# A change to a kernel

A Trainium2 kernel in raw Bass. Each change is traced through the code before it is run; then its result is given, and at the end why.

## The inputs

The reference program's inputs, by name, type and shape:

~~~text
x: float32 [128, 32, 128]
ctx_1024: float32 [128, 257, 128]
mask_BxSxS2_ik1: int32 [128, 32, 257]
L0_xattn_Wq: float32 [128, 128]
L0_xattn_bq: float32 [128]
L0_xattn_Wk: float32 [128, 128]
L0_xattn_bk: float32 [128]
L0_xattn_Wv: float32 [128, 128]
L0_xattn_bv: float32 [128]
L0_xattn_Wo: float32 [128, 128]
L0_xattn_bo: float32 [128]
L0_attn_w_q: float32 [128, 128]
L0_attn_w_k: float32 [128, 32]
L0_attn_w_v: float32 [128, 32]
L0_attn_w_o: float32 [128, 128]
L0_ffn_Wg: float32 [128, 8]
L0_ffn_W1: float32 [8, 128, 256]
L0_ffn_W2: float32 [8, 256, 128]
~~~

## The kernel

This version passes the check below. Parts that the changes do not touch are left out, as marked.

~~~python
from contextlib import ExitStack
import itertools
import numpy as np
import concourse.bass as bass
from concourse import mybir
F32 = mybir.dt.float32
I32 = mybir.dt.int32
F32R = mybir.dt.float32r
BF16 = mybir.dt.bfloat16
ALU = mybir.AluOpType
ACT = mybir.ActivationFunctionType
AX_X = mybir.AxisListType.X
P = 128
HD = 8
NG = 4
SQ = 32
BT = P // SQ
# ... lines 18 to 24 left out
def shape_constants(B, S):
# ... lines 26 to 29 left out
    out["headmask"] = (((c % 32) // HD)[:, None] == np.arange(4)[None, :]).astype(one)
# ... lines 31 to 41 left out
    out["same_query"] = (c[:, None] % SQ == c[None, :] % SQ).astype(one)
    i, k = np.arange(SORTED), np.arange(SLOTS)
    reset = np.broadcast_to((np.arange(8 * SORTED) % SORTED != 0), (P, 8 * SORTED))
    starts = np.broadcast_to(P * i, (P, SORTED))
    tiles = np.broadcast_to(k, (P, SLOTS))
    token = (DENSE + i)[None, :] * P + c[:, None]
    digit = np.concatenate([np.arange(1, 4) * 4 ** r for r in range(14, -1, -1)])
    digit = np.broadcast_to(digit, (P, digit.size))
    out["sorting"] = np.concatenate([c[:, None] < c[None, :], np.ones((P, P)), starts, tiles, token, digit, reset],
                                    axis=1).astype(one)
    out["rank"] = np.broadcast_to(8.0 - np.arange(8), (P, 8)).astype(one).copy()
    return out
_CONSTS = ["ident", "headmask", "rope", "same_expert", "earlier_tile", "rank", "head16", "same_query", "sorting"]
def perceiver_block(nc, x, ctx_in, mask, Wq, bq, Wk, bk, Wv, bv, Wo, bo,
                    w_q, w_k, w_v, w_o, Wg, W1, W2,
                    c_ident, c_head, c_rope, c_same, c_earlier, c_rank, c_head16, c_query, c_sort, out):
    NB, S, D = x.shape
    S2 = ctx_in.shape[1]
    T = NB * S
    NT = T // P
# ... lines 62 to 65 left out
    assert (D, S, NB % BT, S2 - KC * P, E) == (P, SQ, 0, 1, 8)
# ... lines 67 to 72 left out
    with ExitStack() as ctx:
        def sb(name, shape, dt=F32):
            return ctx.enter_context(nc.sbuf_tensor(name, shape, dt))
        def sem(name):
            return ctx.enter_context(nc.semaphore(name))
        banks01 = [ctx.enter_context(nc.psum_tensor(f"bank{i}", [P, 512], F32)) for i in range(2)]
        EB = ctx.enter_context(nc.psum_tensor("energy", [P, NG, 512], F32))
        banks67 = [ctx.enter_context(nc.psum_tensor(f"bank{i}", [P, 512], F32)) for i in (6, 7)]
        psum = [banks01[0][:, :], banks01[1][:, :]] + [EB[:, k, :] for k in range(NG)] \
            + [banks67[0][:, :], banks67[1][:, :]]
        ident = sb("ident", [P, P])
        headmask = sb("headmask", [P, 4])
        rope = sb("rope", [P, 2, S])
        same = sb("same", [P, P])
        earlier = sb("earlier", [P, P])
# ... lines 88 to 100 left out
        sw_q = sb("sw_q", [P, P])
        sw_k = sb("sw_k", [P, NG * HD])
        sw_v = sb("sw_v", [P, NG * HD])
        sw_vg = sb("sw_vg", [P, NG, NG * HD])
        sw_o = sb("sw_o", [P, P])
        wqk = sb("wqk", [P, 4, P])
        wg_s = sb("wg_s", [P, E])
        X = sb("X", [P, NT, P])
# ... lines 109 to 115 left out
        STAT = sb("STAT", [P, NT, BT, 2, NG])
# ... lines 117 to 121 left out
        XV = sb("XV", [P, 4, 2, P])
        xt = XV[:, :, 0, :]
        KB = sb("KB", [P, 4, BT, NG, SQ])
# ... lines 125 to 134 left out
        def sbc(name, shape, dt=F32):
            return cross.enter_context(nc.sbuf_tensor(name, shape, dt))
        KLT = sbc("KLT", [P, NB])
        KLB = sbc("KLB", [P, NB, 16])
        DIFF = sbc("DIFF", [P, 2, 4, NT, NG])
        MIN = sbc("MIN", [P, 4, NT, NG])
        TOTAL = sbc("TOTAL", [P, 4, NT, NG])
        COEF = sbc("COEF", [P, 2, NT, 4 * NG])
        VLT = sbc("VLT", [P, NT, P])
        OC = sbc("OC", [P, 2, BT * P])
# ... lines 145 to 150 left out
        QB = sbc("QB", [P, 2, BT, 4, SQ])
        PR = sbc("PR", [P, BT, NG, KEYS])
        PT = sbc("PT", [P, 2, 2, NG, KEYS])
# ... lines 154 to 159 left out
        QKR = sb("QKR", [P, 4, 2, P])
        QD = sb("QD", [P, 4, BT, 4, SQ])
        SP = sb("SP", [P, 4, BT, P])
        TQ = sb("TQ", [P, 4, 4, P])
        SX = sb("SX", [P, 4, 16, SQ])
        smx = sb("smx", [P, 4, 16])
# ... lines 166 to 178 left out
        def kilobyte(k):
            return QT[:, k * F:(k + 1) * F] if k < 16 else OT[:, (k - 16) * F:(k - 15) * F] if k < 32 else \
                (KB, QD, SX, SP)[(k - 32) // 8][:, (k % 8) // 2][
                    (slice(None),) + ((slice(2 * (k % 2), 2 * (k % 2) + 2),) if k < 48 or k >= 56 else
                                      (slice(8 * (k % 2), 8 * (k % 2) + 8),))]
# ... lines 184 to 193 left out
        CNT, CUM, FULL = (QKR[:, k, :, :].rearrange("p a t -> p (a t)")[:, 0:E * SORTED]
# ... lines 195 to 203 left out
        OTP = SX
        ELAST = DIFF[:, 1, :, :, :]
        CLAST = xt[:, 0, :]
        CLT = xt[:, 1, :]
# ... lines 208 to 214 left out
        cmp_, GT, EQ, PFX = (QKR[:, k, :, :] for k in range(4))
# ... lines 216 to 230 left out
        KEPT = [[OT[:, e * 512:(e + 1) * 512] for e in range(E)],
                [(KB if e < 4 else QD)[:, e % 4, :, :, :].rearrange("p b h q -> p (b h q)") for e in range(E)],
                [(SX if e < 4 else SP)[:, e % 4, :, :].rearrange("p b k -> p (b k)") for e in range(E)]]
# ... lines 234 to 291 left out
        act_spread = sem("act_spread")
        act_r = sem("act_r")
        pool_clv = sem("pool_clv")
        pool_t1 = sem("pool_t1")
        pe_ra = sem("pe_ra")
        pe_rb = sem("pe_rb")
        dve_otn = sem("dve_otn")
        pe_x1 = sem("pe_x1")
        dve_x1 = sem("dve_x1")
        dve_st1 = sem("dve_st1")
        brow_pe = sem("brow_pe")
        brow_ok = sem("brow_ok")
        n1_std = sem("n1_std")
        n1_rstd = sem("n1_rstd")
        n1_shift = sem("n1_shift")
        a_xn = sem("a_xn")
        a_tr = sem("a_tr")
        a_p = sem("a_p")
        a_v = sem("a_v")
        zero_ok = sem("zero_ok")
        ones_ok = sem("ones_ok")
        a_xt = sem("a_xt")
# ... lines 314 to 320 stand in the diff
        a_ex = sem("a_ex")
        a_sum = sem("a_sum")
        a_inv = sem("a_inv")
        a_pn = sem("a_pn")
        a_pt = sem("a_pt")
        a_sp = sem("a_sp")
        a_o = sem("a_o")
        a_so = sem("a_so")
        a_wo = sem("a_wo")
        a_x2 = sem("a_x2")
        a_st = sem("a_st")
        wqk_ok = sem("wqk_ok")
        n2_std = sem("n2_std")
        n2_rstd = sem("n2_rstd")
        r_xn = sem("r_xn")
        r_tr = sem("r_tr")
        r_xt = sem("r_xt")
        r_xh = sem("r_xh")
        r_xl = sem("r_xl")
        w1_h = sem("w1_h")
        w1_l = sem("w1_l")
        r_lg = sem("r_lg")
# ... lines 343 to 371 left out
        x_tiles = x.rearrange("(i b) s d -> (b s) i d", b=BT)
        out_tiles = out.rearrange("(i b) s d -> (b s) i d", b=BT)
        places = list(range(28, -1, -2))
        def wait_reuse(eng, s, v):
            if not (isinstance(v, int) and v <= 0):
                eng.wait_ge(s, v)
# ... lines 378 to 389 left out
        def pipeline(eng, stages, n, width, lags):
            def step(t, j):
                for lag, body in stages:
                    if not isinstance(t, int) or 0 <= t - lag < n:
                        body(t - lag, (j - lag) % width)
            fill = width * ((lags + width - 1) // width + 1)
            for t in range(fill):
                step(t, t % width)
            if n // width - 1 > fill // width:
                with eng.Fori(fill // width, n // width - 1) as i:
                    for j in range(width):
                        step(i * width + j, j)
            for t in range(max(fill, n - width), n + lags):
                step(t, t % width)
        def mm(o, l, r, start=True, stop=True):
            return nc.tensor.matmul(o, l, r, start=start, stop=stop, skip_group_check=True)
# ... lines 406 to 408 left out
        small_x = [(wk_s, Wk), (headmask, c_head), (head16, c_head16), (query, c_query)]
        small_s = [(sw_q, w_q), (sw_k, w_k), (sw_v, w_v), (same, c_same), (earlier, c_earlier),
# ... lines 411 to 413 left out
        N_S = 16 * (len(small_s) + 1 + NG)
        @block.sync
        def _(sp):
# ... lines 417 to 421 left out
            def load_pair(p, k, first):
                if not first:
                    sp.wait_ge(ev_l, p - 3)
                for e in range(2):
                    for b in range(4):
                        rows = slice(32 * b, 32 * b + 32)
                        sp.dma_start(CX[rows, k, e, :, :],
                                     ctx_in[bass.ds(2 * p + e, 1), 0:KEYS, rows]
# ... lines 430 to 432 left out
                for e in range(2):
                    sp.dma_start(MK[:, k, e, :], mask[bass.ds(2 * p + e, 1), :, 0:KEYS]
                                 .broadcast_to([4, SQ, KEYS])).then_inc(ld_mask[k], 16)
# ... lines 436 to 440 left out
            for g in range(NG):
                sp.dma_start(sw_o[g * 32:(g + 1) * 32, :],
                             w_o.rearrange("(k g d) c -> g k d c", k=NG, g=4)[g]).then_inc(ld_s, 16)
            sp.dma_start(ML[:, :], mask.rearrange("(i b) s k -> (b s) i k", b=BT)[:, :, KEYS],
                         allow_slow_non_contiguous=True).then_inc(ld_ml, 16)
            sp.wait_ge(st_vl, 16)
            for b in range(BT):
                sp.dma_start(VLT[b * SQ:(b + 1) * SQ, :, :],
                             v_last.rearrange("(i b a) c -> b a i c", b=BT, a=1)[b].broadcast_to([SQ, NT, P]))\
                    .then_inc(ld_vl, 16)
            sp.wait_ge(fill_ok, 2)
            sp.dma_start(rows_in.rearrange("(k p) c -> p k c", p=P),
                         fill[:, :].rearrange("p (a c) -> p a c", a=1).broadcast_to([P, SLOTS, ROW]))\
# ... lines 454 to 486 left out
        def _(act):
# ... lines 488 to 499 left out
            def evac_x(u, h):
                act.wait_ge(n0_tr, u + 1)
                wait_reuse(act, n0_q, u - 1)
                nc.scalar.activation(xg[:, h, :], psum[7 if h else 1], ACT.Copy).then_inc(n0_xt, 1)
# ... lines 504 to 526 left out
            def evac_values(i, r):
# ... lines 528 to 530 left out
                nc.scalar.activation(VT[:, k, :], psum[6], ACT.Copy).then_inc(ev_w, 1)
            def exponents(i, r, g):
                p, k, t = pair(i, r)
                act.wait_ge(dve_min, 4 * p + (g + 1))
                for e in range(2):
                    b = 2 * (k % 2) + e
                    nc.scalar.activation(PR[:, b, g, :], EB[:, g, e * KEYS:(e + 1) * KEYS], ACT.Exp,
# ... lines 538 to 541 left out
            def step(i, r):
# ... lines 543 to 548 left out
                for g in range(NG):
# ... lines 550 to 561 left out
            def spread(u, j):
# ... lines 563 to 565 left out
                nc.scalar.activation(SPREAD[:, j, :, :].rearrange("p i (h d) -> p (i h) d", d=HD),
                                     COEF[:, 0, 4 * u:4 * u + 4, :].rearrange("p i (h a) -> p (i h) a", a=1)
                                     .broadcast_to([P, 64, HD]), ACT.Copy).then_inc(act_spread, 1)
            def evac_inverse(u, j):
                act.wait_ge(pe_ra, u + 1)
                wait_reuse(act, pool_t1, u - 1)
                nc.scalar.activation(RTO[:, j, :], psum[6 + j][:, :], ACT.Copy).then_inc(act_r, 1)
# ... lines 573 to 578 left out
            nc.scalar.activation(W1H[:, :, :], w1_s[:, :, :], ACT.Copy).then_inc(w1_h, 1)
# ... lines 580 to 586 left out
            def evac_xv(t, j):
                if static(t) and t == 0:
                    act.wait_ge(a_tr, 1)
                else:
                    act.wait_ge(a_v, t)
                wait_reuse(act, a_o, t - 4)
                parts = slice(0, 1) if static(t) and t == 0 else slice(0, 2)
                nc.scalar.activation(XV[:, j, parts, :],
                                     psum[0][:, 0:2 * P].rearrange("p (a c) -> p a c", a=2)[:, parts, :], ACT.Copy)\
                    .then_inc(a_xt, 1)
            def evac_last_values(t, j):
                if static(t) and t == NT - 1:
                    act.wait_ge(a_v, NT)
                    act.wait_ge(a_o, NT - 4)
                    nc.scalar.activation(XV[:, NT % 4, 1, :], psum[0][:, P:2 * P], ACT.Copy).then_inc(a_xt, 1)
            def exp_scores(t, j):
                act.wait_ge(a_sx, t + 1)
                nc.scalar.activation(SX[:, j, :, :], SX[:, j, :, :], ACT.Exp, scale=SCALE).then_inc(a_ex, 1)
            def evac_probs(t, j):
                act.wait_ge(a_pt, t + 1)
                wait_reuse(act, a_o, t - 3)
                nc.scalar.activation(SP[:, j, :, :].rearrange("p b k -> p (b k)"), psum[6][:, :],
                                     ACT.Copy).then_inc(a_sp, 1)
            def evac_o(t, j):
# ... lines 611 to 628 stand in the diff
            def evac_router(u, h):
                act.wait_ge(r_tr, u + 1)
                wait_reuse(act, r_lg, u - 1)
                wait_reuse(act, r_xl, min(u - 1, LATE))
                nc.scalar.activation(xg[:, h, :], psum[h][:, :], ACT.Copy).then_inc(r_xt, 1)
                if u < LATE:
                    nc.scalar.activation(XH[:, u * 512:(u + 1) * 512], psum[h][:, :], ACT.Copy).then_inc(r_xh, 1)
            for u in range(NT // 4):
                evac_router(u, u % 2)
            act.wait_ge(t_act, 1)
            nc.scalar.activation(PRB[:, :, :], PRB[:, :, :], ACT.Exp).then_inc(t_exp, 1)
            nc.scalar.activation(warm[:, :], warm[:, :], ACT.Gelu)
            def gelu(i, e):
                u = i * E + e
                for j in range(FC):
                    act.wait_ge(f_h, u * FC + (j + 1))
                    if j == 0 and not (isinstance(u, int) and u < 2):
                        act.wait_ge(f_y, u - 1)
                    nc.scalar.activation(HT[e % 2][j], psum[2 * (e % 2) + j][:, :], ACT.Gelu)\
                        .then_inc(f_g, 1)
            def keep(i, e):
                act.wait_ge(f_y, i * E + e + 1)
                nc.scalar.activation(KEPT[i][e], psum[4 + e % 2][:, :], ACT.Copy).then_inc(f_keep, 1)
            for u in range(LATE * E):
                gelu(u // E, u % E)
                if u:
                    keep((u - 1) // E, (u - 1) % E)
            keep(LATE - 1, E - 1)
            def evac_rows(t):
                act.wait_ge(s_t, t + 1)
                wait_reuse(act, s_h, t - 2)
                nc.scalar.activation(XST[:, t % 3, :], psum[6 + t % 2][:, 0:P], ACT.Copy).then_inc(s_xt, 1)
            def gelu_rows(t):
                act.wait_ge(s_h, t + 1)
                wait_reuse(act, s_y, t - 2)
                nc.scalar.activation(HST[:, t % 3, :], psum[t % 4][:, 0:F], ACT.Gelu).then_inc(s_g, 1)
            for t in range(SLOTS + 1):
                if t < SLOTS:
                    evac_rows(t)
                if t:
                    gelu_rows(t - 1)
        @block.gpsimd
        def _(pool):
            nc.gpsimd.memset(warm[:, :], 0.0).then_inc(warm_ok, 1)
            nc.gpsimd.memset(ones1[:, :], 1.0).then_inc(ones_ok, 1)
# ... lines 674 to 680 stand in the diff
                    pool.wait_ge(n0_inv, u // 2 + 1)
                wait_reuse(pool, n0_tr, u - 1)
                for j in (2, 3):
                    t = u * 4 + j
                    nc.gpsimd.tensor_scalar(xn[:, h, j, :], X[:, t, :], mv[:, t:t + 1, 0], rstd[:, t:t + 1],
                                            ALU.subtract, ALU.mult).then_inc(n0_xp, 1)
            def queries_by_head(t, k, first):
                if not first:
                    pool.wait_ge(pe_s, 2 * t - 2)
                nc.gpsimd.tensor_tensor(
                    QB[:, k, :, :, :],
                    QT[:, bass.ds(t * P, P)].rearrange("p (b a q) -> p b a q", b=BT, a=1).broadcast_to([P, BT, 4, SQ]),
                    headmask[:, :].rearrange("p (a h c) -> p a h c", a=1, c=1).broadcast_to([P, BT, 4, SQ]),
                    ALU.mult).then_inc(pool_q, 1)
            def masked_keys(k):
                nc.gpsimd.tensor_scalar(MZ[:, k, :, :], MK[:, k, :, :], 0.0, None, ALU.is_equal).then_inc(pool_m, 1)
            def keep_own(t, k):
                pool.wait_ge(ev_o, 2 * t + 2)
                own = OC[:, k, :].rearrange("p (b h q) -> p b h q", b=BT, h=4)
                nc.gpsimd.tensor_tensor(
                    own, own, headmask[:, :].rearrange("p (a h c) -> p a h c", a=1, c=1).broadcast_to([P, BT, 4, SQ]),
                    ALU.mult).then_inc(pool_c, 1)
# ... lines 703 to 705 left out
                nc.gpsimd.tensor_tensor(OT[:, bass.ds(t * P, P)].rearrange("p (b q) -> p b q", b=BT),
# ... lines 707 to 714 left out
                if not (isinstance(t, int) and t < 3):
                    keep_own(t - 3, (h + 1) % 2)
            for u in range(NT // 4):
                norm_queries(u, u % 2)
                if u == 3:
                    pool.wait_ge(ld_wx, N_X)
                    nc.gpsimd.tensor_scalar(SEL_Q[:, :], query[:, :], BIG, None, ALU.mult).then_inc(sel_ok, 1)
                    pool.wait_ge(ld_mask[0], 32)
                    masked_keys(0)
            pool.wait_ge(n0_qt, 1)
            queries_by_head(0, 0, True)
            for k in (1, 2, 3):
                pool.wait_ge(ld_mask[k], 32)
                masked_keys(k)
                if k == 1:
                    queries_by_head(1, 1, True)
            pool.wait_ge(n0_qt, NT // 4)
            pool.wait_ge(brow_sp, 1)
            nc.gpsimd.tensor_tensor(X[:, :, :], X[:, :, :],
                                    BROW[:, :].rearrange("p (a c) -> p a c", a=1).broadcast_to([P, NT, P]),
                                    ALU.add).then_inc(x_biased, 1)
# ... lines 736 to 751 stand in the diff
            pool.wait_ge(klt_ok, 1)
            nc.gpsimd.tensor_tensor(
                KLB[:, :, :], KLT[:, :].rearrange("p (n a) -> p n a", a=1).broadcast_to([P, NB, 16]),
                head16[:, :].rearrange("p (a h) -> p a h", a=1).broadcast_to([P, NB, 16]), ALU.mult)\
                .then_inc(klb_ok, 1)
            pool.wait_ge(ld_ml, 16)
            nc.gpsimd.tensor_scalar(MLB[:, :], ML[:, :], 0.0, BIG, ALU.is_equal, ALU.mult).then_inc(mlb_ok, 1)
            with pool.Fori(2, NT // 2) as i:
                for k in range(2):
                    tile(i, k, False)
            for t in range(NT - 3, NT):
                keep_own(t, t % 2)
            def coefficients(c):
                cs = slice(8 * c, 8 * c + 8)
                pool.wait_ge(m_inv, c + 1)
                for w in range(2):
                    nc.gpsimd.tensor_tensor(COEF[:, w, cs, :].rearrange("p i (g k) -> p k i g", g=NG),
                                            DIFF[:, w, :, cs, :], TOTAL[:, :, cs, :], ALU.mult).then_inc(m_coef, 1)
            def last_values(u, j):
                if u % 2 == 0:
                    pool.wait_ge(m_coef, u + 2)
                wait_reuse(pool, pe_rb, u - 1)
                nc.gpsimd.tensor_tensor(SPREAD[:, 2 + j, :, :].rearrange("p i (h d) -> p (i h) d", d=HD),
                                        VLT[:, 4 * u:4 * u + 4, :].rearrange("p i (h d) -> p (i h) d", d=HD),
                                        COEF[:, 1, 4 * u:4 * u + 4, :].rearrange("p i (h a) -> p (i h) a", a=1)
                                        .broadcast_to([P, 64, HD]), ALU.mult).then_inc(pool_clv, 1)
            def weigh_out(u, j):
                pool.wait_ge(act_r, u + 1)
                wait_reuse(pool, dve_otn, u - 1)
                nc.gpsimd.tensor_tensor(OTP[:, j, :, :].rearrange("p n k -> p (n k)"), OT[:, u * 512:(u + 1) * 512],
                                        RTO[:, j, :], ALU.mult).then_inc(pool_t1, 1)
            pool.wait_ge(pool_o, NT)
            pool.wait_ge(ld_vl, 16 * BT)
            for u in range(NT // 4 + 1):
                if u < NT // 4:
                    if u % 2 == 0:
                        coefficients(u // 2)
                    last_values(u, u % 2)
                if u:
                    weigh_out(u - 1, (u - 1) % 2)
            pool.wait_ge(w1_h, 1)
            nc.gpsimd.tensor_tensor(W1L[:, :, :], w1_s[:, :, :], W1H[:, :, :], ALU.subtract).then_inc(w1_l, 1)
            def rotate(t, j):
                pool.wait_ge(a_tq, 2 * t + 2)
# ... lines 796 to 815 stand in the diff
                                        XH[:, bass.ds(u * 512, 512)], ALU.subtract).then_inc(r_xl, 1)
            for u in range(LATE):
                input_rest(u, u % 2)
            pool.wait_ge(a_x2, NT)
            nc.gpsimd.tensor_copy(PAY[:, :, P:2 * P], X[:, DENSE:NT, :]).then_inc(pay_x, 1)
            pool.wait_ge(ld_s, N_S)
            nc.gpsimd.tensor_copy(PAY[:, :, ROW - 1].bitcast(I32), token_s).then_inc(pay_x, 1)
            pool.wait_ge(pay_x, 2)
            pool.wait_ge(filled, 16)
            pool.wait_ge(r_xn, NT)
            pool.wait_ge(s_gate, 1)
            pool.wait_ge(s_slot, 1)
            for i in range(SORTED):
                nc.gpsimd.indirect_dma_start(rows_in[:, :], bass.IndirectOffsetOnAxis(SLOT[:, i:i + 1], 0),
                                             PAY[:, i, :], None).then_inc(sent, 16)
            for t in range(SLOTS):
                pool.wait_ge(ld_row[group_of(t)], 16)
                pool.wait_ge(s_f, t + 1)
                nc.gpsimd.indirect_dma_start(
                    out.rearrange("b s d -> (b s) d"),
                    bass.IndirectOffsetOnAxis(row(t)[:, ROW - 1:ROW].bitcast(I32), 0),
                    row(t)[:, P:2 * P], None, bounds_check=T - 1, oob_is_err=False).then_inc(st_row, 16)
        @block.tensor
        def _(pe):
# ... lines 840 to 842 left out
            mm(psum[4][0:1, 0:P], bias[:, 2:3], wo_s[:, :]).then_inc(brow_pe, 1)
            pe.wait_ge(ones_ok, 1)
            pe.wait_ge(brow_ok, 1)
            mm(psum[5][:, 0:P], ones1[0:1, :], brow[0:1, :]).then_inc(brow_all, 1)
# ... lines 847 to 852 left out
            def queries(u, h):
                pe.wait_ge(n0_xt, u + 1)
                wait_reuse(pe, n0_qt, u - 1)
                mm(psum[2 + h][:, :], wq_s[:, :], xg[:, h, :]).then_inc(n0_q, 1)
            def keys(i, r):
# ... lines 858 to 860 left out
                mm(psum[0], wk_s[:, :], CT[:, k % 2, :]).then_inc(pe_k, 1)
            def values(i, r):
# ... lines 863 to 867 left out
                for c in range(2 * KC):
                    last = mm(psum[6][:, c * P:(c + 1) * P], CT[:, k % 2, c * P:(c + 1) * P], wv_s[:, :])
                last.then_inc(pe_v, 1)
            def energies(i, r):
# ... lines 872 to 874 left out
                for g in range(NG):
                    rows = slice(32 * g, 32 * g + 32)
                    mm(EB[:, g, :], SEL_Q[rows, :], MZ[rows, k, :, :].rearrange("p e k -> p (e k)"), stop=False)
# ... lines 878 to 880 left out
                for e in range(2):
                    for g in range(NG):
                        rows = slice(32 * g, 32 * g + 32)
                        cols = slice(e * KEYS, (e + 1) * KEYS)
                        last = mm(EB[:, g, cols],
                                  QB[rows, (k // 2) % 2, 2 * (k % 2) + e, :, :].rearrange("p h q -> p (h q)"),
                                  KS[rows, k % 2, cols], start=False)
# ... lines 888 to 899 left out
            def attend(i, r):
# ... lines 901 to 904 left out
                for e in range(2):
                    b = 2 * (k % 2) + e
                    for j in range(KC):
                        for g in range(NG):
                            c = (e * KC + j) * P + 32 * g
                            last = mm(psum[6][32 * g:32 * g + 32, b * P:(b + 1) * P], VT[:, k, c:c + 32],
                                      PT[:, k % 2, e, g, j * P:(j + 1) * P], start=(j == 0), stop=(j == KC - 1))
                    last.then_inc(pe_o, 1)
            def last_energies():
                pe.wait_ge(klb_ok, 1)
                pe.wait_ge(ev_k, NP)
                for t in range(NT):
                    for b in range(BT):
                        n = t * BT + b
                        last = mm(psum[0][32 * b:32 * b + 32, 16 * t:16 * t + 16], QT[:, n * SQ:(n + 1) * SQ],
# ... lines 920 to 938 left out
            for u in range(NT // 4 + 1):
# ... lines 940 to 943 left out
                if u == NT // 4 - 2:
# ... lines 945 to 947 left out
                    mm(psum[4][:, 0:P], CLT, wv_s[:, :]).then_inc(pe_vl, 1)
                    mm(psum[5][:, 0:P], wk_s[:, :], CLT).then_inc(pe_kl, 1)
# ... lines 950 to 961 left out
            for k in range(4):
                for b in range(BT):
                    last = mm(psum[2 + k][32 * b:32 * b + 32, 0:NT * 2 * NG],
# ... lines 965 to 982 left out
                    last = tr(psum[j][:, i * P:(i + 1) * P], SPREAD[:, 2 + j, i, :])
                last.then_inc(pe_rb, 1)
            def out_project(u, j):
                pe.wait_ge(dve_otn, u + 1)
                wait_reuse(pe, dve_x1, u - 1)
                for i in range(4):
                    last = mm(psum[2 + j][:, i * P:(i + 1) * P],
                              OTP[:, 2 + j, :, :].rearrange("p n k -> p (n k)")[:, i * P:(i + 1) * P], wo_s[:, :])
                last.then_inc(pe_x1, 1)
            for u in range(NT // 4 + 1):
                if u < NT // 4:
                    turn_inverse(u, u % 2)
                    turn_last(u, u % 2)
                if u:
                    out_project(u - 1, (u - 1) % 2)
            pe.wait_ge(wqk_ok, 9 + NG)
            pe.wait_ge(ld_s, N_S)
            pe.wait_ge(dve_x1, NT // 4)
            def turn_x(t, j):
                pe.wait_ge(a_xn, t + 1)
                wait_reuse(pe, a_xt, t)
# ... lines 1004 to 1012 stand in the diff
                for b in range(BT):
                    for g in range(NG):
# ... lines 1015 to 1028 stand in the diff
                wait_reuse(pe, a_sp, t)
                for b in range(BT):
                    last = tr(psum[6][:, b * P:(b + 1) * P],
                              SX[:, j, 4 * b:4 * b + 4, :].rearrange("p n k -> p (n k)"))
                last.then_inc(a_pt, 1)
            def weigh_values(t, j):
                pe.wait_ge(a_sp, t + 1)
                pe.wait_ge(a_xt, t + 2)
                wait_reuse(pe, a_x2, t)
                for b in range(BT):
# ... lines 1039 to 1050 stand in the diff
                wait_reuse(pe, r_xt, u - 1)
                wait_reuse(pe, r_xh, min(u - 1, LATE))
                for j in range(4):
                    pe.wait_ge(r_xn, 4 * u + (j + 1))
                    t = 4 * u + j
                    last = tr(psum[h][:, j * P:(j + 1) * P], PAY[:, t - DENSE, 0:P] if t >= DENSE else xn[:, h, j, :])
                last.then_inc(r_tr, 1)
            def logits(u, h):
                pe.wait_ge(r_xt, u + 1)
                wait_reuse(pe, r_cp, u - 1)
                for j in range(4):
                    last = mm(psum[2 + h][:, j * E:(j + 1) * E], xg[:, h, j * P:(j + 1) * P], wg_s[:, :])
                last.then_inc(r_lg, 1)
            for u in range(NT // 4 + 1):
                if u < NT // 4:
                    turn_router(u, u % 2)
                if u:
                    logits(u - 1, (u - 1) % 2)
            pe.wait_ge(ld_ffn, 32)
            pe.wait_ge(w1_l, 1)
            pe.wait_ge(r_xl, LATE)
            pe.wait_ge(r_cp, NT // 4)
            def hidden(i, e, between):
                u = i * E + e
                for j in range(FC):
                    if not (isinstance(u, int) and u < 2):
                        pe.wait_ge(f_g, (u - 2) * FC + (j + 1))
                    for k, (w_part, x_part) in enumerate(((W1H, XL), (W1L, XH), (W1H, XH))):
                        last = mm(psum[2 * (e % 2) + j][:, :], w_part[:, e, j * P:(j + 1) * P],
# ... lines 1080 to 1082 left out
            def expand(i, e, between):
# ... lines 1084 to 1087 left out
                for t in range(4):
                    for j in range(FC):
                        last = mm(psum[4 + e % 2][:, t * P:(t + 1) * P], HT[e % 2][j][:, t * P:(t + 1) * P],
# ... lines 1091 to 1096 left out
            def router_step(k):
# ... lines 1098 to 1102 left out
                elif k <= nb:
                    last = mm(psum[7][:, 0:3], same[:, :], cnt[:, :])
                elif k == nb + 1:
                    mm(psum[7][:, 0:1], same[:, :], cnt[:, 0:1])
                    for a in range(HALVES):
                        for c in range(a + 1):
                            last = mm(psum[7][:, 1 + a:2 + a], earlier[:, :] if c == a else same[:, :],
# ... lines 1110 to 1113 left out
                else:
                    own = KEY[:, DENSE:NT, :].rearrange("p i e -> p (i e)")
                    mm(psum[7][:, 0:SORTED * E], ones_s, own)
                    last = mm(psum[7][:, SORTED * E:2 * SORTED * E], before_s, own)
# ... lines 1118 to 1139 left out
            def hidden_rows(t):
# ... lines 1141 to 1146 left out
                for j in range(FC):
                    last = mm(psum[t % 4][:, j * P:(j + 1) * P],
                              expert_w1(t)[:, j * P:(j + 1) * P], XST[:, t % 3, :])
                last.then_inc(s_h, 1)
            def expand_rows(t):
# ... lines 1152 to 1155 left out
                for j in range(FC):
                    last = mm(psum[4 + t % 2][:, 0:P], HST[:, t % 3, j * P:(j + 1) * P],
# ... lines 1158 to 1168 left out
        def _(dve):
# ... lines 1170 to 1175 left out
            def moments(st_sem, tiles=slice(0, NT)):
# ... lines 1177 to 1182 left out
                V.tensor_tensor(mv[:, tiles, 1], mv[:, tiles, 1], mv[:, tiles, 1], ALU.mult).then_inc(dve_c, 1)
                V.tensor_scalar(std[:, tiles], std[:, tiles], 1.0 / D, EPS, ALU.mult, ALU.add).then_inc(dve_c, 1)
                V.tensor_scalar(mv[:, tiles, 0], mv[:, tiles, 0], 0.5, None, ALU.mult).then_inc(dve_c, 1)
                chain[0] += 3
                dve.wait_ge(dve_c, chain[0])
                V.scalar_tensor_tensor(std[:, tiles], mv[:, tiles, 1], 0.25, std[:, tiles], ALU.mult, ALU.add).then_inc(st_sem, 1)
            def inverse_root(rs_sem, done=None, tiles=slice(0, NT)):
                dve.wait_ge(rs_sem, 1)
                link(V.reciprocal(rstd[:, tiles], std[:, tiles]))
                if done is not None:
                    V.scalar_tensor_tensor(shift[:, tiles], mv[:, tiles, 0], -1.0, rstd[:, tiles], ALU.mult, ALU.mult)\
                        .then_inc(done, 1)
            def normalise(dst, src, tile):
                return V.tensor_scalar(dst, src,
                                       mv[:, bass.ds(tile, 1), 0], rstd[:, bass.ds(tile, 1)],
                                       ALU.subtract, ALU.mult)
# ... lines 1199 to 1205 left out
            def quarter_moments(q):
# ... lines 1207 to 1210 left out
                moments(n0_std, slice(q * TX, (q + 1) * TX))
            def quarter_norm(q):
                part = slice(q * TX, (q + 1) * TX)
# ... lines 1214 to 1227 left out
            V.tensor_scalar(qbias[:, :], bias[:, 0:1], -SCALE, None, ALU.mult).then_inc(n0_bias, 1)
# ... lines 1229 to 1241 left out
            def key_minimum(i, r, g):
# ... lines 1243 to 1246 left out
                V.tensor_reduce(STAT[:, bass.ds(t, 1), b:b + 2, 1, g:g + 1].rearrange("p a b g -> p (a b g)"),
                                EB[:, g, :].rearrange("p (e k) -> p e k", e=2), AX_X, ALU.min).then_inc(dve_min, 1)
            def evac_out(i, r):
# ... lines 1250 to 1253 left out
                half = slice((k % 2) * 2 * P, (k % 2) * 2 * P + 2 * P)
# ... lines 1255 to 1293 left out
            stat = EB[:, :, 0:NT * 2 * NG].rearrange("p k (i s g) -> p k i s g", i=NT, s=2)
            for k in range(4):
                V.tensor_tensor(ELAST[:, k, :, :],
                                psum[0].rearrange("p (i g k) -> p k i g", i=NT, g=NG)[:, k],
                                MLB[:, :].rearrange("p (i a) -> p i a", a=1).broadcast_to([P, NT, NG]),
# ... lines 1299 to 1312 left out
            for k in range(4):
                V.tensor_tensor(TOTAL[:, k, :, :], DIFF[:, 0, k, :, :], stat[:, k, :, 0, :], ALU.mult)\
# ... lines 1315 to 1330 left out
                xi = X[:, 4 * u:4 * u + 4, :].rearrange("p i c -> p (i c)")
                V.tensor_tensor(xi, xi, psum[2 + j], ALU.add).then_inc(dve_x1, 1)
            def cross_statistics(u):
                dve.wait_ge(dve_x1, u + 1)
                for t in range(4 * u, 4 * u + 4):
                    V.bn_stats(stats[:, t, :], X[:, t, :]).then_inc(dve_st1, 1)
            invert(0)
            invert(1)
            for u in range(NT // 4 + 1):
                if u < NT // 4:
                    add_last(u, u % 2)
                if u in (0, 1):
                    invert(2 + u)
                if u:
                    cross_residual(u - 1, (u - 1) % 2)
                    cross_statistics(u - 1)
            dve.wait_ge(dve_st1, 2 * NT)
            moments(n1_std)
            inverse_root(n1_rstd, n1_shift)
            def rotary(t, j):
                dve.wait_ge(a_p, t + 1)
                wait_reuse(dve, a_qk, t - 3)
# ... lines 1353 to 1369 stand in the diff
                V.tensor_reduce(ssum[:, j, :], SX[:, j, :, :], AX_X, ALU.add).then_inc(a_sum, 1)
            def invert_sums(t, j):
                dve.wait_ge(a_sum, t + 1)
                V.reciprocal(sinv[:, j, :], ssum[:, j, :]).then_inc(a_inv, 1)
            def residual(t, j):
                dve.wait_ge(a_wo, t + 1)
                xi = X[:, bass.ds(t, 1), :].rearrange("p a c -> p (a c)")
                V.tensor_tensor(xi, xi, psum[7][:, P:2 * P], ALU.add).then_inc(a_x2, 1)
            def statistics(t, j):
                dve.wait_ge(a_x2, t + 1)
                V.bn_stats(stats[:, bass.ds(t, 1), :].rearrange("p a s -> p (a s)"),
                           X[:, bass.ds(t, 1), :].rearrange("p a c -> p (a c)")).then_inc(a_st, 1)
            pipeline(dve, [(4, sum_probs), (4, invert_sums), (6, residual), (3, shift_scores), (6, statistics),
                           (1, rotary)], NT, 4, 6)
            dve.wait_ge(a_st, NT)
            moments(n2_std)
            inverse_root(n2_rstd)
            def norm_router(u, h):
                wait_reuse(dve, r_tr, u - 1)
                for j in range(4):
                    t = u * 4 + j
                    normalise(PAY[:, t - DENSE, 0:P] if t >= DENSE else xn[:, h, j, :], X[:, t, :], t).then_inc(r_xn, 1)
# ... lines 1392 to 1401 left out
            def over_experts(v):
                return v.rearrange("p (i a) -> p i a", a=1).broadcast_to([P, NT, E])
            link(V.tensor_reduce(rmx[:, :], PRB[:, :, :], AX_X, ALU.max))
            V.tensor_tensor(PRB[:, :, :], PRB[:, :, :], over_experts(rmx[:, :]), ALU.subtract).then_inc(t_act, 1)
            dve.wait_ge(t_exp, 1)
            link(V.tensor_reduce(rmx[:, :], PRB[:, :, :], AX_X, ALU.add))
            link(V.reciprocal(any_[:, :], rmx[:, :]))
            V.tensor_tensor(PRB[:, :, :], PRB[:, :, :], over_experts(any_[:, :]), ALU.mult).then_inc(t_dve, 1)
# ... lines 1410 to 1414 left out
            dve.wait_ge(wqk_ok, 9 + NG)
            for r, place in enumerate(places):
                now = digits[:, 0, :] if r == 0 else trial[:, :]
                for k in range(3):
                    last = V.tensor_scalar(QKR[:, k, :, :].rearrange("p a t -> p (a t)"), prt, now[:, k:k + 1].bitcast(F32), 0.0, ALU.is_ge, ALU.add,
                                           accum_out=cnt[:, k:k + 1])
                last.then_inc(t_dve, 1)
                if r + 1 < nb:
                    link(V.tensor_tensor(trial_next[:, :], thr[:, :].broadcast_to([P, 3]), digits[:, r + 1, :],
# ... lines 1424 to 1427 left out
                link(V.tensor_scalar(digit_at[:, :], digit[:, :], float(1 << place), None, ALU.mult))
                if r + 1 < nb:
                    link(V.tensor_tensor(trial[:, :], trial_next[:, :], digit_at[:, :].broadcast_to([P, 3]),
# ... lines 1431 to 1441 left out
            for a in range(HALVES):
                link(V.tensor_scalar(need[:, a:a + 1], psum[7][:, 0:1], -1.0, float(CAP), ALU.mult, ALU.add))
# ... lines 1444 to 1447 left out
            link(V.tensor_tensor(PFX[:, :, :], PFX[:, :, :], EQ[:, :, :], ALU.mult))
# ... lines 1449 to 1451 left out
            def choose(a, z):
                part = slice(a, z)
                n = z - a
                def over(v):
                    return v[:, part].rearrange("p (i a) -> p i a", a=1).broadcast_to([P, n, E])
                by_rank = rank[:, :].rearrange("p (a e) -> p a e", a=1).broadcast_to([P, n, E])
                key, sel, prb, rt = KEY[:, part, :], SEL[:, part, :], PRB[:, part, :], RT[:, part, :]
                link(V.tensor_tensor(rt, prb, sel, ALU.mult))
                link(V.scalar_tensor_tensor(key, sel, -1.0, rt, ALU.add, ALU.add))
                link(V.tensor_reduce(any_[:, part], key, AX_X, ALU.max))
                link(V.tensor_scalar(rmx[:, part], any_[:, part], 0.0, None, ALU.is_lt))
                link(V.copy_predicated(key, over(rmx).bitcast(I32), prb))
                link(V.tensor_reduce(any_[:, part], key, AX_X, ALU.max))
                link(V.tensor_tensor(key, key, over(any_), ALU.is_equal))
                link(V.tensor_tensor(key, key, by_rank, ALU.mult))
                link(V.tensor_reduce(rmx[:, part], key, AX_X, ALU.max))
                return V.tensor_tensor(key, by_rank, over(rmx), ALU.is_equal)
            def gates(a, z):
                return V.tensor_tensor(GATE[:, a:z, :], KEY[:, a:z, :], PRB[:, a:z, :], ALU.mult)
# ... lines 1471 to 1473 left out
            def add(i, e, outputs, done):
                for t in range(4):
                    xi = X[:, bass.ds(i * 4 + t, 1), :].rearrange("p a c -> p (a c)")
                    V.scalar_tensor_tensor(xi, outputs[:, t * P:(t + 1) * P],
                                           GATE[:, bass.ds(i * 4 + t, 1), e], xi, ALU.mult, ALU.add)\
                        .then_inc(done, 1)
            V.tensor_reduce(PAY[:, :, 2 * P], GATE[:, DENSE:NT, :], AX_X, ALU.max).then_inc(s_gate, 1)
# ... lines 1481 to 1485 left out
            def over_tiles(v):
                return v.rearrange("p (e a) -> p e a", a=1).broadcast_to([P, E, SORTED])
            needed, upto, base = (TILES[:, k, :] for k in range(3))
            link(V.tensor_copy(CNT[:, :, :], counted))
            link(V.tensor_tensor_scan(flat(CUM[:, :, :]), reset_s, flat(CNT[:, :, :]), 0.0, ALU.mult, ALU.add))
            link(V.tensor_tensor(FULL[:, :, :], over_tiles(CUM[:, :, SORTED - 1]),
                                 start_s.rearrange("p (a i) -> p a i", a=1).broadcast_to([P, E, SORTED]), ALU.is_gt))
            link(V.tensor_reduce(needed, FULL[:, :, :], AX_X, ALU.add))
# ... lines 1494 to 1497 left out
            link(V.scalar_tensor_tensor(CUM[:, :, :], over_tiles(base), float(P), CUM[:, :, :], ALU.mult, ALU.add))
            link(V.tensor_tensor(CUM[:, :, :], CUM[:, :, :], KEY[:, DENSE:NT, :].rearrange("p i e -> p e i"), ALU.mult))
            link(V.tensor_reduce(SLOTF[:, :], CUM[:, :, :].rearrange("p e i -> p i e"), AX_X, ALU.add))
            V.tensor_copy(SLOT[:, :], SLOTF[:, :]).then_inc(s_slot, 1)
            link(V.tensor_tensor(PAST[:, :, :], upto[0:1].rearrange("p (a e) -> p a e", a=1).broadcast_to([1, SLOTS, E]),
                                 tile_s[0:1].rearrange("p (t a) -> p t a", a=1).broadcast_to([1, SLOTS, E]), ALU.is_le))
            link(V.tensor_reduce(OWNF[:, :], PAST[:, :, :], AX_X, ALU.add))
# ... lines 1505 to 1513 left out
            def add_rows(t):
                dve.wait_ge(s_y, t + 1)
                V.scalar_tensor_tensor(row(t)[:, P:2 * P], psum[4 + t % 2][:, 0:P], row(t)[:, 2 * P:2 * P + 1],
                                       row(t)[:, P:2 * P], ALU.mult, ALU.add).then_inc(s_f, 1)
# ... lines 1518 to 1534 left out
    B, S, D = inputs["x"].shape
# ... lines 1536 to 1544 left out
~~~

## The check

Each version is built for the chip and then run in the instruction-level simulator with its race detector on. The run must end, and the outputs must be finite and agree with the reference within bounds. A version can fail by a data race, a semaphore race, a deadlock, NaN or inf, wrong values, a read of memory that it has not written, or a refusal by the build. The simulator fills memory that was never written with NaN and refuses most reads of bytes that still belong to an earlier tile. The race detector takes semaphore waits and drains, with what follows from them, as order. Queue order serves between TensorE's matmuls and transposes, except in the row-tile case below; on another engine it does not order a compute instruction's write after an earlier compute instruction's read, whatever the distance. It also counts as data races, when nothing orders them, two engines on one PSUM bank and 32-partition quadrant, reads included; two matmuls from different row tiles of one tiling mode into one bank and quadrant; and two Pool instructions in which different Q7 cores both read or both write the same 16 partitions, the cores being counted from each operand's start partition. A wait on an engine's compute instruction covers its earlier compute instructions. Most reads of SBUF or PSUM bytes last written under another tensor's name are refused, padding included.

## Change 1, to the kernel above

~~~diff
--- before.py
+++ after.py
@@ -314,7 +314,6 @@
         a_tq = sem("a_tq")
         a_qk = sem("a_qk")
         a_kb = sem("a_kb")
-        a_qd = sem("a_qd")
         a_s = sem("a_s")
         a_mx = sem("a_mx")
         a_sx = sem("a_sx")
@@ -611,18 +610,9 @@
                 act.wait_ge(a_o, t + 1)
                 wait_reuse(act, a_wo, t - 3)
                 nc.scalar.activation(SO[:, j, :], psum[7][:, 0:P], ACT.Copy).then_inc(a_so, 1)
-            def own_keys(t, j):
-                act.wait_ge(a_qk, t + 1)
-                wait_reuse(act, a_s, t - 3)
-                for g in range(NG):
-                    rows = slice(g * 32, g * 32 + 32)
-                    last = nc.scalar.activation(KB[rows, j, :, g, :],
-                                                QKR[rows, j, 1, :].rearrange("p (b k) -> p b k", b=BT), ACT.Copy)
-                last.then_inc(a_kb, 1)
-            act.wait_ge(zero_ok, 1)
             act.wait_ge(n1_shift, 1)
             centre(0, 0)
-            pipeline(act, [(5, evac_probs), (2, own_keys), (0, evac_xv), (1, evac_last_values), (3, exp_scores), (5, evac_o),
+            pipeline(act, [(5, evac_probs), (0, evac_xv), (1, evac_last_values), (3, exp_scores), (5, evac_o),
                            (-1, centre)], NT, 4, 6)
             act.wait_ge(n2_std, 1)
             nc.scalar.activation(std[:, :], std[:, :], ACT.Sqrt).then_inc(n2_rstd, 1)
@@ -674,7 +664,6 @@
             nc.gpsimd.memset(zero_row[:, :], 0.0)
             nc.gpsimd.memset(fill[:, 0:ROW - 1], 0.0).then_inc(fill_ok, 1)
             nc.gpsimd.memset(fill[:, ROW - 1:ROW].bitcast(I32), NOWHERE).then_inc(fill_ok, 1)
-            nc.gpsimd.memset(KB[:, :, :, :, :], 0.0).then_inc(zero_ok, 1)
             nc.gpsimd.memset(sw_vg[:, :, :], 0.0).then_inc(zero_ok, 1)
             def norm_queries(u, h):
                 if u % 2 == 0:
@@ -736,16 +725,17 @@
             tile(1, 0, False)
             tile(1, 1, False)
             pool.wait_ge(ld_s, N_S)
-            pool.wait_ge(zero_ok, 2)
+            pool.wait_ge(zero_ok, 1)
             nc.gpsimd.tensor_copy(digits[:, :, :].rearrange("p r k -> p (r k)"), digit_s).then_inc(wqk_ok, 1)
-            qv = sw_q[:, :].rearrange("p (h a f) -> p h a f", h=NG * 4, a=2)
+            qv = sw_q[:, :].rearrange("p (k g a f) -> p k g a f", k=NG, g=4, a=2)
             kv = sw_k[:, :].rearrange("p (k g a f) -> p k g a f", k=NG, g=1, a=2)
             for a in range(2):
                 for w, s in ((0, a), (1, 1 - a)):
-                    nc.gpsimd.tensor_copy(wqk[:, w, :].rearrange("p (h a f) -> p h a f", h=NG * 4, a=2)[:, :, a, :],
-                                          qv[:, :, s, :]).then_inc(wqk_ok, 1)
                     nc.gpsimd.tensor_copy(
-                        wqk[:, 2 + w, :].rearrange("p (k g a f) -> p k g a f", k=NG, g=4, a=2)[:, :, :, a, :],
+                        wqk[:, w, :].rearrange("p (g k a f) -> p k g a f", k=NG, g=4, a=2)[:, :, :, a, :],
+                        qv[:, :, :, s, :]).then_inc(wqk_ok, 1)
+                    nc.gpsimd.tensor_copy(
+                        wqk[:, 2 + w, :].rearrange("p (g k a f) -> p k g a f", k=NG, g=4, a=2)[:, :, :, a, :],
                         kv[:, :, :, s, :].broadcast_to([P, NG, 4, 4])).then_inc(wqk_ok, 1)
             for g in range(NG):
                 nc.gpsimd.tensor_copy(sw_vg[:, g, g * HD:(g + 1) * HD], sw_v[:, g * HD:(g + 1) * HD]).then_inc(wqk_ok, 1)
@@ -796,20 +786,20 @@
                 wait_reuse(pool, a_s, t - 3)
                 nc.gpsimd.tensor_tensor(QKR[:, j, :, :], TQ[:, j, 0::2, :], TQ[:, j, 1::2, :], ALU.add)\
                     .then_inc(a_qk, 1)
-            def spread_queries(t, j):
+            def spread_keys(t, j):
                 pool.wait_ge(a_qk, t + 1)
                 nc.gpsimd.tensor_tensor(
-                    QD[:, j, :, :, :],
-                    QKR[:, j, 0, :].rearrange("p (b a q) -> p b a q", b=BT, a=1).broadcast_to([P, BT, 4, SQ]),
-                    headmask[:, :].rearrange("p (a h c) -> p a h c", a=1, c=1).broadcast_to([P, BT, 4, SQ]),
-                    ALU.mult).then_inc(a_qd, 1)
+                    KB[:, j, :, :, :],
+                    QKR[:, j, 1, :].rearrange("p (b a q) -> p b a q", b=BT, a=1).broadcast_to([P, BT, NG, SQ]),
+                    headmask[:, :].rearrange("p (a h c) -> p a h c", a=1, c=1).broadcast_to([P, BT, NG, SQ]),
+                    ALU.mult).then_inc(a_kb, 1)
             def normalise_probs(t, j):
                 pool.wait_ge(a_inv, t + 1)
                 nc.gpsimd.tensor_tensor(
                     SX[:, j, :, :], SX[:, j, :, :],
                     sinv[:, j, :].rearrange("p (n a) -> p n a", a=1).broadcast_to([P, 16, SQ]),
                     ALU.mult).then_inc(a_pn, 1)
-            pipeline(pool, [(2, rotate), (4, normalise_probs), (2, spread_queries)], NT, 4, 6)
+            pipeline(pool, [(2, rotate), (4, normalise_probs), (2, spread_keys)], NT, 4, 6)
             def input_rest(u, h):
                 pool.wait_ge(r_xh, u + 1)
                 nc.gpsimd.tensor_tensor(XL[:, bass.ds(u * 512, 512)], xg[:, h, :],
@@ -1004,9 +994,9 @@
                 tr(psum[0][:, 0:P], xn[:, 0, j, :]).then_inc(a_tr, 1)
             def project(t, j):
                 pe.wait_ge(a_xt, t + 1)
-                wait_reuse(pe, a_tq, 2 * t - 2)
+                wait_reuse(pe, a_tq, 2 * t)
                 for w in range(4):
-                    last = mm(psum[2 + j % 2][:, w * P:(w + 1) * P], wqk[:, w, :], xt[:, j, :])
+                    last = mm(psum[1][:, w * P:(w + 1) * P], wqk[:, w, :], xt[:, j, :])
                 last.then_inc(a_p, 1)
             def self_values(t, j):
                 wait_reuse(pe, a_xt, t + 1)
@@ -1015,14 +1005,17 @@
                         last = mm(psum[0][32 * g:32 * g + 32, P + 32 * b:P + 32 * b + 32],
                                   xt[:, j, b * SQ:(b + 1) * SQ], sw_vg[:, g, :])
                 last.then_inc(a_v, 1)
+            def await_scores(t, j):
+                pe.wait_ge(a_qk, t + 1)
+                pe.wait_ge(a_kb, t + 1)
+                wait_reuse(pe, a_sx, t - 1)
             def scores(t, j):
-                pe.wait_ge(a_kb, t + 1)
-                pe.wait_ge(a_qd, t + 1)
-                wait_reuse(pe, a_sx, t - 1)
                 for b in range(BT):
-                    last = mm(psum[4 + j % 2][:, b * P:(b + 1) * P],
-                              QD[:, j, b, :, :].rearrange("p h q -> p (h q)"),
-                              KB[:, j, b, :, :].rearrange("p h q -> p (h q)"))
+                    for h in range(4):
+                        rows = slice(32 * h, 32 * h + 32)
+                        last = mm(EB[32 * b:32 * b + 32, h, (j % 2) * P:(j % 2 + 1) * P],
+                                  QKR[rows, j, 0, b * SQ:(b + 1) * SQ],
+                                  KB[rows, j, b, :, :].rearrange("p g k -> p (g k)"))
                 last.then_inc(a_s, 1)
             def turn_probs(t, j):
                 pe.wait_ge(a_pn, t + 1)
@@ -1039,12 +1032,12 @@
                     for g in range(4):
                         last = mm(psum[7][32 * g:32 * g + 32, b * SQ:(b + 1) * SQ],
                                   XV[:, (j + 1) % 4, 1, b * SQ:(b + 1) * SQ],
-                                  SP[:, j, b, g * SQ:(g + 1) * SQ])
+                                  SP[:, j, g, b * SQ:(b + 1) * SQ])
                 last.then_inc(a_o, 1)
             def project_out(t, j):
                 pe.wait_ge(a_so, t + 1)
                 mm(psum[7][:, P:2 * P], SO[:, j, :], sw_o[:, :]).then_inc(a_wo, 1)
-            pipeline(pe, [(3, scores), (6, project_out), (1, project), (0, turn_x), (5, weigh_values),
+            pipeline(pe, [(3, await_scores), (6, project_out), (3, scores), (1, project), (0, turn_x), (5, weigh_values),
                           (1, self_values), (4, turn_probs)], NT, 4, 6)
             pe.wait_ge(a_x2, NT)
             def turn_router(u, h):
@@ -1353,17 +1346,18 @@
                 for w in range(2):
                     V.tensor_tensor(
                         TQ[:, j, w::2, :].rearrange("p w (b s) -> p w b s", b=BT),
-                        psum[2 + j % 2][:, :].rearrange("p (w b s) -> p w b s", w=4, b=BT)[:, w::2],
+                        psum[1][:, :].rearrange("p (w b s) -> p w b s", w=4, b=BT)[:, w::2],
                         rope[:, w, :].rearrange("p (c d s) -> p c d s", c=1, d=1)
                         .broadcast_to([P, 2, BT, SQ]), ALU.mult).then_inc(a_tq, 1)
             def shift_scores(t, j):
                 dve.wait_ge(a_s, t + 1)
-                V.tensor_reduce(smx[:, j, :], psum[4 + j % 2][:, :].rearrange("p (n k) -> p n k", n=16), AX_X,
+                energy = EB[:, :, (j % 2) * P:(j % 2 + 1) * P].rearrange("p h (g k) -> p h g k", g=NG)
+                V.tensor_reduce(smx[:, j, :].rearrange("p (h g) -> p h g", h=4), energy, AX_X,
                                 ALU.max).then_inc(a_mx, 1)
                 wait_reuse(dve, a_pt, t - 3)
                 dve.wait_ge(a_mx, t + 1)
-                V.tensor_tensor(SX[:, j, :, :], psum[4 + j % 2][:, :].rearrange("p (n k) -> p n k", n=16),
-                                smx[:, j, :].rearrange("p (n a) -> p n a", a=1).broadcast_to([P, 16, SQ]),
+                V.tensor_tensor(SX[:, j, :, :].rearrange("p (h g) k -> p h g k", h=4), energy,
+                                smx[:, j, :].rearrange("p (h g a) -> p h g a", h=4, a=1).broadcast_to([P, 4, NG, SQ]),
                                 ALU.subtract).then_inc(a_sx, 1)
             def sum_probs(t, j):
                 dve.wait_ge(a_ex, t + 1)
~~~

### Trace

1. The hunks, in order.
- Semaphore `a_qd` is removed.
- ScalarE: `own_keys` (writer of `KB`, increments `a_kb`) and `act.wait_ge(zero_ok, 1)` are removed.
- Pool: the `KB` memset is removed, so `zero_ok` has one increment.
- Pool: the `zero_ok` wait drops to 1; `wqk` columns are laid out `(g k a f)` instead of `(k g a f)`.
- Pool: `spread_queries` (wrote `QD`) becomes `spread_keys` (writes `KB[:, j]`, increments `a_kb`).
- TensorE `project`: writes `psum[1]` instead of `psum[2 + j % 2]` and waits `a_tq >= 2t`.
- TensorE `scores`: the waits move into `await_scores`; 16 matmuls of 32 rows write `EB[32b:32b+32, h, (j % 2)*128 ...]`.
- `weigh_values`: the `SP` indices `b` and `g` swap; the stage list gains `await_scores`.
- VectorE: `rotary` reads `psum[1]`; `shift_scores` reads `EB[:, :, (j % 2)*P:(j % 2 + 1)*P]`.

2. Counts. `zero_ok` is incremented once, by the `sw_vg` memset, and Pool waits for 1 before copying into `sw_vg`. `wqk_ok` gets 1 + 8 + NG increments, equal to `9 + NG`. `a_kb` gets one increment per tile and TensorE waits `t + 1`. `QD` keeps its later users `KEPT` and `kilobyte`, and in `KEPT[1]` ScalarE's `keep` writes it before any printed read. The uses of `kilobyte` are left out. The counts agree.

3. `KB` without its memset. `spread_keys` writes `KB[:, j, :, :, :]` whole, shape [128, 4, 4, 32], so no zero fill is needed. Can it overwrite a slot that `scores` still reads? For t = 4, j = 0: `rotate(4)` has `wait_reuse(pool, a_s, t - 3)`, that is `a_s >= 1`, so `scores(0)` is complete before `rotate(4)`, and `spread_keys(4)` waits `a_qk >= 5` on it. The same `a_s` wait guards `QKR[:, 0]`, which `scores` now reads directly. Pool operands all start at partition 0. `headmask` was loaded before Pool's earlier `ld_wx` wait. Both slots are guarded.

4. `project` on one bank. `rotary` increments `a_tq` twice per tile. `project(1)` waits `a_tq >= 2`, both reads of tile 0; `project(NT-1)` waits `2NT - 2`. `rotary(t)` waits `a_p >= t + 1`. Bank 1 therefore alternates strictly between TensorE and VectorE. Is there a cycle? `project(t)` and `rotary(t)` both sit at step t + 1, and `rotary(t-1)` at step t needs only `project(t-1)` and earlier-step work. Earlier uses of `psum[1]` end before `pe.wait_ge(dve_x1, NT // 4)`, as far as the printed chain `dve_otn`, `pe_x1`, `dve_x1` goes; the body of `add_last` is left out. No fault shows here.

5. Layout of the scores. Row 32h + 8k + d of `QKR[:, j, 0]` is query head (k, g = h); the same row of the keys is key head k. `headmask[c, g]` is 1 where `(c % 32) // 8 == g`, so column block g of `KB` keeps key head g only. The matmul for (b, h) gives out[query, (g, key)] at partitions 32b, bank h of `EB`: K = 32, M = 32, N = 128. `SX[:, j]` becomes (h, g, key); `turn_probs` transposes block h, giving `SP[(g key), j, h, (b query)]`, and `weigh_values` reads `SP[:, j, g, b*SQ:...]` with its g playing h. The output partition block stays g, as `sw_o` expects. The arithmetic is consistent.

6. Row tiles. Each h is a different row tile (`rows = slice(32 * h, ...)`) and writes its own bank, `EB[:, h]` = `psum[2 + h]`. Different b land in different quadrants. Across tiles, row tile h always writes bank 2 + h. No two row tiles meet in one bank and quadrant. Each matmul has `start=True` and nothing accumulates, so cleared bits do no harm.

7. Double buffering of the scores. Before the change tile t used `psum[4 + j % 2]`, two separate banks, and `wait_reuse(pe, a_sx, t - 1)` was enough. Now `EB` is [128, 4, 512] fp32, one 2 KiB bank per h, and the parity only picks columns: even tiles bytes 0 to 511 of banks 2 to 5, odd tiles bytes 512 to 1023 of the same banks. `scores` writes all four quadrants of all four banks, and `shift_scores` reads `energy = EB[:, :, ...]` on all 128 partitions of all four banks. The Trainium skill, page "PSUM — Partial Sum Buffer", states that two engines on one bank and quadrant collide even at disjoint columns, and that guarding must go by bank and quadrant. The question: is `scores(t+1)` ordered after `shift_scores(t)`?

8. The waits ahead of `scores(1)`, at TensorE step 4 (fill = 4 × (2 + 1) = 12, so these steps are unrolled).
- `await_scores(1)`: `a_qk >= 2`, `a_kb >= 2`, and `wait_reuse(pe, a_sx, 0)`, which is skipped since the value is 0.
- `project_out(-2)` does not run.
- `a_qk >= 2` comes from `rotate(1)` at Pool step 3, which waits `a_tq >= 4`, that is `rotary(1)` at VectorE step 2. `shift_scores(0)` is at VectorE step 3, later in that queue, so this wait does not cover it.
- `normalise_probs` has lag 4 and first runs at Pool step 4, after `spread_keys(1)`.
- TensorE step 3 ran `scores(0)`, `project(2)` with `a_tq >= 4`, `turn_x(3)` and `self_values(2)`. Those two wait on `a_xn` and `a_xt` from ScalarE steps 2 and 3: `centre(3)` and `evac_xv(2)` at step 2, `evac_xv(3)` at step 3.
- In ScalarE's list `evac_xv` precedes `exp_scores`, so `evac_xv(3)` comes before `exp_scores(0)` and its `a_sx >= 1`. The waits of `centre` are left out, but `centre(3)` is issued at step 2, before any stage that touches `a_sx`.
- `turn_probs(0)`, which depends on `shift_scores(0)` through `a_pn`, is last in step 4, after `scores(1)`.
No printed wait puts `scores(1)` after `shift_scores(0)`.

9. The opposite order. `shift_scores(0)` waits `a_s >= 1`, and then `a_mx >= 1` on its own reduce; `a_pt >= -3` is skipped. `scores(1)` raises `a_s` to 2, which nothing in `shift_scores(0)` needs. So VectorE's reads of banks 2 to 5 and TensorE's writes into the same banks and quadrants are unordered in both directions.

10. A middle trip, t = 7 at step 10. `await_scores(7)` waits `a_sx >= 6`, tile 5. `project_out(4)` now precedes `scores` and waits `a_so >= 5`, which traces back to tile 4. `project(8)` at step 9 waited `a_tq >= 16`, `rotary(7)` at VectorE step 8, which follows `shift_scores(5)` only. `shift_scores(6)` at step 9 stays uncovered. The last trip is alike: `scores(NT-1)` waits `a_sx >= NT - 2`, tile NT − 3, leaving tile NT − 2 open.

11. Remaining places. The new operands are legal: both matmul inputs start at partition 32h in SBUF, and each VectorE instruction has one PSUM input with three free dimensions. The removed ScalarE waits went with `own_keys`; `exp_scores` and `evac_probs` keep their own. No space is added.

12. Weighing. Counts, layout, row tiles and bank 1 close. The one fault found is the bank conflict of steps 7 to 10: the TensorE writes of `scores(t+1)` against the VectorE reads of `shift_scores(t)` in banks 2 to 5. It lacks an ordering on every schedule and is first met at tiles 0 and 1. The version should build and then be reported as a data race on PSUM.

Verdict before the run: it fails with a data race (chance of passing: 6 in 100).

### Result

The version failed with a data race.

~~~text
PsumBankConflict: PSUM bank conflict (core 0): PE WRITE(energy) and the earlier DVE READ(energy) both use PSUM bank 2, partitions 0-31, and nothing orders them: the earlier instruction is DVE instruction #812 and engine PE is only synchronized with DVE instructions through #810.
Prior Instruction I-7767 : DVE TensorTensor wait:S[a_mx]>=1 out=[dt.float32@SX_set:[[2048, 128], [1, 512]]] in=[dt.float32@energy_set:[[2048, 128], [512, 4], [1, 128]], dt.float32@smx_set:[[64, 128], [1, 16], [0, 32]]] op=AluOpType.subtract  update:S[a_sx]++1
Current Instruction I-4673 :  PE Matmult wait:S[a_kb]>=2 out=[dt.float32@energy_set+128:[[2048, 32], [1, 128]]] in=[dt.float32@KB_set+512:[[2048, 32], [1, 128]], dt.float32@QKR_set+256:[[1024, 32], [1, 32]]] start_tensor_calc=True stop_tensor_calc=True tile_size=(32, 32) tile_position=(0, 0) 
~~~

## Trying a fix

Steps 7 and 8 found this: DVE #812 is `shift_scores(0)`'s subtract reading bank 2, and PE, synchronized only through #810, starts `scores(1)` after `a_kb>=2`. Both parities share banks 2 to 5, so `await_scores(t)` must require `a_sx >= t`; its `t - 1` served separate banks.

~~~diff
--- before.py
+++ after.py
@@ -1009,5 +1009,5 @@
                 pe.wait_ge(a_qk, t + 1)
                 pe.wait_ge(a_kb, t + 1)
-                wait_reuse(pe, a_sx, t - 1)
+                wait_reuse(pe, a_sx, t)
             def scores(t, j):
                 for b in range(BT):
~~~

`a_sx >= t` means the subtract of tile t − 1 is complete, and the earlier reduce with it, before any score matmul of tile t. That read sits at VectorE step t + 2 and needs only TensorE work through step t + 2, while `scores(t)` runs at step t + 3, so no cycle appears. Counts and space are unchanged. The remaining risk is a second fault in the new layout or in left-out lines that relied on the removed waits. Chance of passing: 88 in 100.

The patched version passed the check.

The run confirms that the simulator accepts the wait; the patched version was not run on a chip. It cures the fault with a true order. It gives up the overlap of `scores(t)` with `shift_scores(t - 1)`, which on the printed lines only tiles 1 and 2 still had. The rest of the change stays. The parity `(j % 2) * P` in `scores` and `energy` now serves nothing, though it does no harm.

## Why change 1 failed

The rule comes from the Trainium skill, page "PSUM — Partial Sum Buffer": two engines on one bank and quadrant collide even at disjoint columns. Before the change `psum[4 + j % 2]` put neighbouring tiles in different banks, so waiting for the tile two back protected the reads. A chip would be harmed when the accesses overlap: status 1004 and wrong reads.

The trace in hindsight. Steps 7 to 9 decided it and named the reported pair.

Step 8, "`evac_xv(3)` at step 3": `turn_x(3)` and `self_values(2)` both wait `a_xt >= 3`, which is `evac_xv(2)` at step 2.

Step 10, "`shift_scores(6)` at step 9 stays uncovered": `a_so >= 5` is `evac_o(4)`, which ScalarE issues after `exp_scores(6)` and its `a_sx >= 7`, so it is covered. "leaving tile NT − 2 open" is false by the same chain, which holds from t = 3 on. On the printed lines only `scores(1)` and `scores(2)` are open, so the `scores(t+1)` of step 12 holds for t = 0 and 1 alone. For `scores(2)`, `a_sx >= 1` covers tile 0 only and `project_out(-1)` does not run; the failing run did not get that far.

Steps 2, 4 and 8 rested on left-out lines (uses of `kilobyte`, `add_last`, `centre`). The patched version settles steps 2 and 4, and the layout of step 5, in the simulator; the message settles step 8.

To carry over. When a double buffer in PSUM moves from alternating banks to alternating columns of one bank, recount the reuse wait as for a single buffer: a writer on another engine must be ordered after the previous tile's last reader in the same bank and quadrant, by its own wait or by a chain of other waits. Check the first trips of the pipeline separately, since skipped stages remove orderings that later trips get indirectly.
